# A change to a kernel

A Trainium2 kernel in raw Bass. Each change is traced through the code before it is run; then its result is given, and at the end why.

## The inputs

The reference program's inputs, by name, type and shape:

~~~text
x: float32 [6250, 256]
src: int32 [100000]
dst: int32 [100000]
L0_gnn_W0: float32 [256, 256]
L0_gnn_b0: float32 [256]
L0_gnn_g0: float32 [256]
L0_gnn_beta0: float32 [256]
L0_gnn_W1: float32 [256, 256]
L0_gnn_b1: float32 [256]
L0_gnn_g1: float32 [256]
L0_gnn_beta1: float32 [256]
L0_mix_w_qkv: float32 [768, 256, 5]
L0_mix_bn_gamma: float32 [768]
L0_mix_bn_beta: float32 [768]
L0_mix_w_dw: float32 [768, 1, 5]
L0_mix_w_pw: float32 [768, 32, 1]
L0_mix_w_res: float32 [256, 512, 1]
L0_mix_b_res: float32 [256]
L0_ffn_W_fx: float32 [256, 512]
L0_ffn_b_fx: float32 [512]
L0_ffn_W_x: float32 [256, 512]
L0_ffn_b_x: float32 [512]
L0_ffn_W_slice: float32 [64, 64]
L0_ffn_b_slice: float32 [64]
L0_ffn_W_q: float32 [64, 64]
L0_ffn_W_k: float32 [64, 64]
L0_ffn_W_v: float32 [64, 64]
L0_ffn_W_out: float32 [512, 256]
L0_ffn_b_out: float32 [256]
L0_ffn_temperature: float32 [1, 8, 1, 1]
~~~

## The kernel

This version passes the check below. Parts that the changes do not touch are left out, as marked.

~~~python
import concourse.bass as bass
from concourse import mybir
from contextlib import ExitStack
F32 = mybir.dt.float32
BF16 = mybir.dt.bfloat16
I32 = mybir.dt.int32
U16 = mybir.dt.uint16
ALU = mybir.AluOpType
ACT = mybir.ActivationFunctionType
AX = mybir.AxisListType
N, D = 6250, 256
P = 128
PT, NT = 125, 50
# ... lines 14 to 30 left out
ROUND = 16
PACK = 4
RG = 4
UNR = 5
NM = NT
HALVES = 2 * NSL // ROUND
AHEAD = 2
XR = 4
SLOTS = 2 * (NM - 1) + 13
CH3 = 3 * D
NG = 16
H, HD, G = 8, 64, 64
HG = H * G
LN_EPS = 1e-5
MAXN = 0.9999899864196777
ATANH_MAXN = 6.102372169494629
PARTS = (slice(0, 112), slice(112, PT))
def rows_dma(eng, dst, src, sem):
    for p in PARTS:
        eng.dma_start(dst[p], src[p]).then_inc(sem, 16)
# ... lines 51 to 61 stand in the diff
        return (4,), (5,)
    return ((0,), (1,)) if back else ((2,), (3,))
Y_FIRST_BANKS = (0, 1), (2, 3)
STATS = {"totals": 1, "turns": 2, "ranked": 3, "means": 4, "mu": 5, "gram": 6, "off": 7, "cw": 9, "bnsums": 10, "ends": 11}
FOLD = {"bx": 1, "lb": 2, "wx": 3, "wc": 5}
FED = {"tok": 1, "osT": 2, "attn": 3}
GROUPS = [4] * 10 + [3, 2, 2, 1, 1, 1]
assert sum(GROUPS) == NT
STAGES = ("W", "N", "M", "L", "D", "C", "Q", "V", "X", "Z", "R", "S", "B", "H", "T", "U", "O")
AFTER = {"O": "W", "T": "U", "H": "T", "B": "H", "X": "Z", "D": "C", "L": "D", "M": "L", "N": "M", "W": "N", "R": "S", "Q": "V"}
PE_COST = {"O": 1.2, "W": 1.6, "L": 2.1, "D": 0.6, "H": 1.6, "T": 0.6}
DVE_COST = {"N": 1.6, "M": 1.4, "X": 1.9, "Z": 1.0, "S": 1.3, "V": 1.3, "B": 0.45, "U": 0.5, "R": 0.2, "Q": 0.4}
X1_RING, BASE_RING, XL_RING = 3, 3, 3
EVEN_UNTIL = 215
EVEN_PACE = 4
def second_layer_plan():
    starts = [sum(GROUPS[:g]) for g in range(len(GROUPS))]
    group_of = [g for g, n in enumerate(GROUPS) for _ in range(n)]
    at, nxt, plan = {}, {st: 0 for st in STAGES}, []
    counts = {st: len(GROUPS) if st in "SRVQ" else NT for st in STAGES}
# ... lines 82 to 149 left out
    def link(self, ins):
        ins.then_inc(self.sem, 1)
        self.count += 1
        self.eng.wait_ge(self.sem, self.count)
# ... lines 154 to 191 left out
def gps_kernel(nc, a, out):
    ctx = ExitStack()
    with ctx:
        def sb(name, shape, dt=F32):
            return ctx.enter_context(nc.sbuf_tensor(name, shape, dt))
# ... lines 197 to 205 left out
        whole = sb("whole", [P, 3 * NT * 257])
        nodes_all = whole[:, 0:NT * D]
        nodes = nodes_all[0:PT, :].rearrange("p (t c) -> p t c", c=D)
# ... lines 209 to 218 left out
        arena_a = sb("arena_a", [P, 4750])
        arena_b = sb("arena_b", [P, 16 * 257 + 2 * GRP * PT])
        def carve(arena, at, shape, dt=F32, parts=P):
# ... lines 222 to 224 left out
            words = n if dt in (F32, I32) else (n + 1) // 2
# ... lines 226 to 234 left out
        e_src, o = carve(arena_a, o, [EQ], I32, PT)
        code, o = carve(arena_a, o, [EQ], I32, PT)
        reach, _ = carve(arena_a, o - EQ, [NGRP], I32, NT)
# ... lines 238 to 241 left out
        s_dst, o = carve(arena_a, 0, [NGA], I32)
        s_row, o = carve(arena_a, o, [NSL])
        assert o <= 2 * NCK * P - 2 * (NQ // PACK)
        slot_row, o = carve(arena_a, 2 * NCK * P, [NSL], I32, 1)
        need_row, o = carve(arena_a, o, [2, NQ], U16, 1)
        tile_row, o = carve(arena_a, o, [NQ], F32, 1)
        pack_row, _ = carve(arena_a, 2 * NCK * P - 2 * (NQ // PACK), [NQ // PACK], I32, 1)
# ... lines 249 to 269 left out
        split_i = keys.bitcast(I32)
        gam, o = carve(arena_b, 16 * 257 + 2 * GRP * PT - 2 * D, [D], F32, PT)
        bet, o = carve(arena_b, o, [D], F32, PT)
        ident = sb("ident", [P, P])
        perm = sb("perm", [NT, NT])
        rank_cols = sb("rank_cols", [NT, 3])
        ones = sb("ones", [P, P])
        iota_row = sb("iota_row", [P, PT])
        bin_id = sb("bin_id", [P, NT + 1])
        counts = sb("counts", [P, NT + 1])
        bins_i = sb("bins_i", [P, 2, NT + 1], I32)
        tile_cols = sb("tile_cols", [NT, 6])
        pair_end, last_step, first_less, tile_quads, idle_before = (tile_cols[:, k:k + 1] for k in (0, 2, 3, 4, 5))
        lane = sb("lane", [P, 1], I32)
        block_id = sb("block_id", [P, NCK], I32)
        sign = sb("sign", [P, 7])
        sign_b = sb("sign_b", [P, 3, NCK])
        flip = sb("flip", [P, 6])
        flip_b = sb("flip_b", [P, 4, NCK])
        ones3 = sb("ones3", [3, P], BF16)
        lnst = sb("lnst", [PT, NT, 6])
        mean = sb("mean", [PT, NT])
        cols = sb("cols", [PT, 4, NT])
        wT = [sb(f"w{l}T", [P, 2, D]) for l in range(2)]
        gbias3 = [sb(f"gbias3_{l}", [3, D], BF16) for l in range(2)]
# ... lines 295 to 312 left out
        y_ring, wa = carve(big, NT * 257 + HIN * 257, [Y_PARTS * Y_PART, D], F32, PT)
# ... lines 314 to 324 left out
        e_tmp, wa = carve(big, NT * 257 + 6 * 5 * D, [2, EQ], I32, PT)
# ... lines 326 to 376 left out
        assert o <= 4750
        m_out, _ = carve(arena_b, 16 * 257 + 2 * GRP * PT - 4 * D, [4, D])
        x2_all = mixo
        tok, o = carve(arena_b, 0, [4, 257])
        tokT, o = carve(arena_b, o, [2, HG])
        osT = tokT.rearrange("p a b -> p (a b)")[0:HD, :].rearrange("p (h c) -> p h c", c=P)
        stok, o = carve(arena_b, o, [HG], F32, HD)
        attnT = stok
        qT, o = carve(arena_b, o, [HG], F32, HD)
        kT, o = carve(arena_b, o, [HG], F32, HD)
        vv, o = carve(arena_b, o, [HG], F32, HD)
        attn, o = carve(arena_b, o, [HG], F32, HD)
        assert o <= 16 * 257 + 2 * GRP * PT - 4 * D
        w_small = sb("w_small", [P, 4, HD])
        b_x8 = sb("b_x8", [H, HD])
        b_x8T = sb("b_x8T", [HD, H])
        b_sl = sb("b_sl", [3, G])
        inv_temp = sb("inv_temp", [P, H])
        lbias3 = sb("lbias3", [3, HG], BF16)
# ... lines 396 to 402 stand in the diff
        xl_shift = fac
        order_row = sb("order_row", [1, NT], I32)
        ps = ctx.enter_context(nc.psum_tensor("ps", [P, 8, 512], F32))
        sems = {}
        def s(name):
            if name not in sems:
                sems[name] = sem(name)
            return sems[name]
        sort_buf = {}
        at = 1 + sum(range(1, 8))
        for level in range(8, 18):
            sort_buf[level] = ((at + 1) % 2, (at + 1 + level - 7) % 2)
            at += 1 + (level - 7) + 7
        def run_halves(v, width, gap):
            g = v[:, 0:width].rearrange("p (g c) -> p g c", c=2 * gap)
            return g[:, :, 0:gap], g[:, :, gap:2 * gap]
        def tile_numbers(engine):
            held = {}
            def tile_of(k):
# ... lines 422 to 429 left out
        def y_all_stored(engine):
            for j in range(Y_PARTS):
                engine.wait_ge(s(f"y_stored{j}"), 32 * len(range(j, NT // Y_PART, Y_PARTS)))
# ... lines 433 to 441 left out
        def _(sp):
            sp.dma_start(e_src, a["src"].rearrange("(p c) -> p c", c=EQ)).then_inc(s("edges_loaded"), 16)
            sp.dma_start(code, a["dst"].rearrange("(p c) -> p c", c=EQ)).then_inc(s("edges_loaded"), 16)
            for k in range(5):
                rows_dma(sp, nodes[:, 10 * k:10 * k + 10, :], x_d[:, 10 * k:10 * k + 10, :], s(f"nodes_back{k}"))
# ... lines 447 to 467 left out
            def store_xn(k):
                sp.wait_ge(s("xn_ready"), 10 * (k + 1))
                rows_dma(sp, xn_d[:, 10 * k:10 * k + 10, :], nodes[:, 10 * k:10 * k + 10, :], s("xn_stored"))
            def store_y(k):
                sp.wait_ge(s("xw_kept"), Y_PART * (k + 1))
                rows_dma(sp, table_d[0][:, Y_PART * k:Y_PART * (k + 1), :],
                         y_ring[:, Y_PART * (k % Y_PARTS):Y_PART * (k % Y_PARTS + 1), :], s(f"y_stored{k % Y_PARTS}"))
# ... lines 475 to 478 left out
            def tell_landed(l, grp):
# ... lines 480 to 482 left out
                sp.sem_inc(s("landed"), GRP)
# ... lines 484 to 487 left out
            def free_slots(l, first):
                _, quads_before = nc.values_load_multi_w_load_instructions(
                    free_row[0:1, l, first:first + 16], [mybir.EngineType.SP], min_val=1, max_val=2 * NQ,
                    skip_runtime_bounds_check_because="a sum of clamped counts, held to one or more by a maximum before it is stored")
                return quads_before
            for first in range(0, NGRP - RG, 16):
                quads_before = free_slots(0, first)
                for grp in range(first, min(first + 16, NGRP - RG)):
                    tell_landed(0, grp + 1)
                    sp.wait_ge(s("agg_made"), quads_before[grp - first])
                    sp.sem_inc(s("slots_free"), 1)
# ... lines 499 to 510 left out
            for first in range(0, NGRP - RG, 16):
                quads_before = free_slots(1, first)
                for grp in range(first, min(first + 16, NGRP - RG)):
                    tell_landed(1, grp + 1)
                    sp.wait_ge(s("agg_made"), quads_before[grp - first])
                    sp.sem_inc(s("slots_free"), 1)
# ... lines 517 to 534 left out
            sp.wait_ge(s("xn_stored"), 160)
            y_all_stored(sp)
            first_rows_stored(sp)
        @block.gpsimd
        def _(pool):
            po = Order(pool, s("pool_order"))
            iota = dict(base=0, channel_multiplier=0, allow_small_or_imprecise_dtypes=True)
            po.link(pool.memset(keys, PADKEY))
            po.link(pool.iota(bin_id[:, :], [[1, NT + 1]], **iota))
            po.link(pool.memset(ones[:, :], 1.0))
            po.link(pool.memset(ones3[:, :], 1.0))
            po.link(pool.memset(ident[:, :], 0.0))
            po.link(pool.affine_select(out=ident[:, :], in_=ident[:, :], compare_op=ALU.not_equal, fill=1.0, base=0,
                                       pattern=[[-1, P]], channel_multiplier=1))
            po.link(pool.iota(iota_row[:, :], [[1, PT]], **iota))
            po.link(pool.iota(tcmp, [[1, NSL]], **iota))
            po.link(pool.memset(minus_p, -float(P)))
            po.link(pool.memset(counts[:, 0:1], 0.0))
            po.link(pool.iota(lane[:, :], [[0, 1]], base=0, channel_multiplier=1))
            po.link(pool.iota(block_id[:, :], [[1, NCK]], base=0, channel_multiplier=0))
# ... lines 555 to 560 stand in the diff
            def gather_group(l, grp):
                slot = grp % RG
                if grp >= RG:
                    pool.wait_ge(s("slots_free"), (grp - RG + 1) + (NGRP - RG) * l)
                for k in range(GRP):
                    n = grp * GRP + k
                    pool.indirect_dma_start(
                        gat[:, GRP * slot + k, 0:D], None, table[l],
                        bass.IndirectOffsetOnAxis(ap=s_dst[:, n:n + 1], axis=0)).then_inc(s(f"gathered{slot}"), 16)
            for l in range(2):
                if l == 0:
                    pool.wait_ge(s("dst_ready"), 1)
                    pool.wait_ge(s("ring_free"), 1)
                    y_all_stored(pool)
                else:
                    pool.wait_ge(s("ring_free"), 2)
                    first_rows_stored(pool)
                for grp in range(NGRP):
                    gather_group(l, grp)
        @block.scalar
        def _(act):
            ao = Order(act, s("act_order"))
            act.wait_ge(s("bins_ready"), 1)
            act.wait_ge(s("consts_set"), 1)
            for t in range(1, SUMMED):
                ins = act.activation(counted, bin_f, ACT.Relu, bias=bin_id[0:PT, t:t + 1], scale=-1.0, accum_out=counts[0:PT, t:t + 1])
                ao.link(ins)
            act.sem_inc(s("counts_ready"), 1)
            act.wait_ge(s("var_ready"), 1)
            act.activation(cols[:, 1, :], cols[:, 0, :], ACT.Sqrt).then_inc(s("std_ready"), 1)
            for l in range(2):
# ... lines 592 to 609 stand in the diff
                    act.wait_ge(s("xw_made"), t - 1)
                act.activation(yT_ring[:, 2 * (t % 2):2 * (t % 2) + 2, :],
                               ps[:, banks[t % len(banks)], 0:2 * PT].rearrange("p (k c) -> p k c", k=2), ACT.Copy).then_inc(s("xwT_ready"), 1)
            def keep_y(t, banks):
                act.wait_ge(s("xw_made"), t + 1)
                part = t // Y_PART
                if part >= Y_PARTS and t % Y_PART == 0:
                    act.wait_ge(s(f"y_stored{part % Y_PARTS}"), 32 * (part // Y_PARTS))
                act.activation(y_ring[:, t % (Y_PARTS * Y_PART), :], ps[0:PT, banks[t % len(banks)], 0:D], ACT.Copy).then_inc(s("xw_kept"), 1)
            def keep_tiles(level, back):
                if (level, back) in Y_TILES:
                    first, stop = Y_TILES[level, back]
                    turned, made = y_banks(level, back)
                    for t in range(first, stop + 1):
                        if t < stop:
# ... lines 625 to 636 stand in the diff
            act.activation(muT.unsqueeze(2), ps[:, 3, 0:2 * P].rearrange("p (k c) -> p k c", k=2)[:, :, 0:1], ACT.Copy).then_inc(s("mu_ready"), 1)
            for level in range(8, 18):
                gap = 1 << (level - 8)
                blocks = NCK - 1 if level <= 14 else NCK
                for k in range(2):
                    act.wait_ge(s("runs_turned"), 2 * (level - 8) + k + 1)
                    width = (4 if k == 0 else blocks - 4) * P
                    if level == 17 and k == 0:
                        continue
                    src = ps[:, k, 0:width] if level == 17 else run_halves(ps[:, k, :], width, gap)[1]
                    dst = upper if level == 17 else upper[:, 2 * P * k:2 * P * k + width // 2].rearrange("p (g c) -> p g c", c=gap)
                    act.activation(dst, src, ACT.Copy).then_inc(s("upper_out"), 1)
# ... lines 649 to 664 stand in the diff
                    act.activation(cov, ps[:, 6:8, 0:D], ACT.Copy, scale=1.0 / N).then_inc(s("cov_ready"), 1)
                    act.wait_ge(s("stats_made"), STATS["off"])
                    act.activation(off_row, ps[0:1, 5, 2 * P:4 * P], ACT.Copy).then_inc(s("off_ready"), 1)
                if level == 14:
                    act.wait_ge(s("bnvar_ready"), 1)
                    act.activation(prod[:, 1, :], prod[:, 0, :], ACT.Sqrt).then_inc(s("bnstd_ready"), 1)
            act.wait_ge(s("halves_split"), 1)
            act.activation(split_f, split_i[:, 1, 0:(NCK - 1) * P], ACT.Copy).then_inc(s("halves_ready"), 1)
            act.wait_ge(s("mixw_ready"), 1)
            act.wait_ge(s("mw_ready"), 5)
            act.wait_ge(s("pairs_made"), 1)
            for dst, src in ((wqkv_w_flat, wqkv_flat), (wblock_w_flat, wblock_flat), (wres_w_flat, wres_flat), (bres_w, bres), (qbias_w, qbias3)):
                act.activation(dst, src, ACT.Copy).then_inc(s("weights_moved"), 1)
            for l in range(2):
                def first_half(grp):
                    for k in range(GRP // 2):
                        act.activation(away_b[:, k, :], iota_row[:, :], ACT.Abs, bias=s_row[:, grp * GRP + k:grp * GRP + k + 1])
                def onehots(grp, rest=False, l=l):
                    made = (grp - RG + 1) * (GRP // QS) + NQ * l
# ... lines 684 to 686 left out
                    for k in range(GRP // 2 if rest else 0, GRP):
                        ins = act.activation(far[:, k, :], iota_row[:, :], ACT.Abs, bias=s_row[:, grp * GRP + k:grp * GRP + k + 1])
                    ao.link(ins)
                    ao.link(act.activation(onehot[:, GRP * (grp % RG):GRP * (grp % RG + 1), :], far, ACT.Relu, scale=-1.0, bias=ones[:, 0:1]))
                    act.sem_inc(s("onehot_ready"), 1)
# ... lines 692 to 696 left out
                def mix_slot(i, l=l):
# ... lines 698 to 708 left out
                    if t is not None:
                        act.wait_ge(s("o_ready"), g(t) + 1)
                        ao.link(act.activation(junk[:, 0:2 * D], o_ring[:, t % 2, :], ACT.Square, accum_out=c(t, 3)))
                        act.sem_inc(s("on2_ready"), 1)
# ... lines 713 to 720 left out
                    if t is not None:
                        act.wait_ge(s("s_made"), g(t) + 1)
                        ao.link(act.activation(cat[:, t % 3, CH3:].rearrange("p (a b) -> p a b", a=2), ps[0:PT, 0:2, 0:CH3 // 2], ACT.Copy))
                        act.sem_inc(s("s_kept"), 1)
                        ao.link(act.activation(junk[:, CH3:], cat[:, t % 3, CH3:], ACT.Square, accum_out=c(t, 1)))
                        act.sem_inc(s("norms2_ready"), 1)
                    t = at_slot(i, 12)
                    if t is not None:
                        act.wait_ge(s("ft_kept"), g(t) + 1)
                        ao.link(act.activation(junk[:, 0:D], ft[:, t % 2, :], ACT.Square, accum_out=nf2[:, g(t):g(t) + 1]))
# ... lines 731 to 740 left out
                    if t is not None:
# ... lines 742 to 745 left out
                        act.sem_inc(s("relu_done"), 1)
# ... lines 747 to 771 left out
                def first_steps(half):
# ... lines 773 to 775 left out
                    for g in range(len(FIRST_GROUPS)):
                        if VAR_HALF[g] + 1 == half:
                            ts = first_group(g)
                            act.wait_ge(s("var_ready"), g + 2)
                            act.activation(cols[:, 1, ts], cols[:, 0, ts], ACT.Sqrt).then_inc(s("std_ready"), 1)
# ... lines 781 to 787 left out
                def factor_root():
                    act.wait_ge(s("norm2_ready"), 2)
                    ao.link(act.activation(mean[:, :], fac[:, :], ACT.Sqrt))
                    act.activation(nf2[:, :], mean[:, :], ACT.Tanh).then_inc(s("ftanh_ready"), 1)
# ... lines 792 to 828 left out
                def second_step(st, k):
# ... lines 830 to 838 left out
                    if st in ("S", "V"):
                        ts = group_tiles(k)
                        act.wait_ge(s("var_ready"), ROOTS[st, k])
                        act.activation(cols[:, 1, ts], cols[:, 0, ts], ACT.Sqrt).then_inc(s("std_ready"), 1)
# ... lines 843 to 847 left out
                    if st == "C":
# ... lines 849 to 851 left out
                        act.activation(xl_ring[:, k % XL_RING, 0:D], acc[:, k, 0:D], ACT.Identity,
                                       bias=xl_shift[:, k:k + 1], scale=cols[:, 2, k:k + 1]).then_inc(s("xl_ready"), 1)
# ... lines 854 to 864 left out
                if l == 0:
# ... lines 866 to 871 left out
                    for half in range(LAST_HALF + 1):
                        if half < SLOTS:
                            mix_slot(half)
                        if half == SLOTS:
                            act.sem_inc(s("mix_tiles_done"), 1)
# ... lines 877 to 908 left out
            act.activation(attn, attn, ACT.Exp, scale=HD ** -0.5).then_inc(s("exp_done"), 1)
# ... lines 910 to 919 left out
        def _(pe):
# ... lines 921 to 962 left out
            def turn_tile(t, banks):
                pe.wait_ge(s("xn_ready"), t + 1)
                if t >= len(banks):
                    pe.wait_ge(s("xwT_ready"), t - len(banks) + 1)
                for k in range(2):
                    mm = pe.transpose(ps[:, banks[t % len(banks)], k * PT:(k + 1) * PT], nodes[:, t, k * P:(k + 1) * P], ident[0:PT, 0:PT])
# ... lines 969 to 976 left out
            def y_tiles(first, stop, turned, made):
                for t in range(first, stop + 1):
                    if t < stop:
                        turn_tile(t, turned)
                    if t > first:
# ... lines 982 to 989 left out
            y_tiles(0, Y_FIRST, *Y_FIRST_BANKS)
            pe.wait_ge(s("xw_kept"), Y_FIRST)
# ... lines 992 to 997 left out
            def gram_tiles(level, back):
                for t in range(*GRAM_TILES[level, back]):
# ... lines 1000 to 1004 left out
            def channel_sums():
                pe.wait_ge(s("centred_used"), NT)
                pe.sem_inc(s("stats_made"), 1)
# ... lines 1008 to 1096 left out
            for l in range(2):
# ... lines 1098 to 1191 left out
                def set_up(tick):
                    if tick == 0:
# ... lines 1194 to 1196 left out
                        pe.transpose(ps[0:NT, 1, 0:PT], nf2[:, :], ident[0:PT, 0:PT]).then_inc(s("ranks_turned"), 1)
# ... lines 1198 to 1332 left out
        def _(dve):
# ... lines 1334 to 1350 left out
            link(dve.scalar_tensor_tensor(out=bin_f, in0=quot, scalar=-float(NT), in1=e_src, op0=ALU.mult, op1=ALU.add))
            dve.sem_inc(s("bins_ready"), 1)
# ... lines 1353 to 1355 left out
            for t in range(SUMMED, NT):
                link(dve.tensor_scalar(eq_ring[2 + t % 2], bin_b, float(t), 0.0, ALU.is_lt, ALU.add, accum_out=counts[0:PT, t:t + 1]))
            do.mark(dve.memset(counts[0:PT, NT:NT + 1], float(EQ)))
            do.wait()
            dve.sem_inc(s("counts_ready"), 1)
            def take_ranks():
# ... lines 1362 to 1365 left out
                do.mark(dve.tensor_copy(held, ps[:, 7, 0:NT + 1]))
                do.mark(dve.memset(to_tile[:, 0:1], 0.0))
                do.wait()
                do.mark(dve.tensor_tensor(to_tile[:, 1:SUMMED], held[:, 1:SUMMED], held[:, 0:SUMMED - 1], ALU.subtract))
                do.mark(dve.tensor_copy(to_tile[:, SUMMED:NT + 1], held[:, SUMMED:NT + 1]))
                do.wait()
                link(dve.tensor_tensor(size, to_tile[:, 1:NT + 1], to_tile[:, 0:NT], ALU.subtract))
                link(dve.scalar_tensor_tensor(out=order, in0=size, scalar=64.0, in1=bin_id[:, 0:NT], op0=ALU.mult, op1=ALU.add))
                link(dve.tensor_tensor(less, order.unsqueeze(1).to_broadcast([P, NT, NT]), order.unsqueeze(2).to_broadcast([P, NT, NT]), ALU.is_lt))
                link(dve.tensor_reduce(rank, less, AX.X, ALU.add))
                dve.sem_inc(s("ranks_ready"), 1)
                for t in range(NT):
                    if t >= EQ_RING:
                        dve.wait_ge(s("eq_used"), t - EQ_RING + 1)
                    dve.tensor_scalar(eq_ring[t % EQ_RING], bin_b, float(t), rank[0:PT, t:t + 1], ALU.is_equal, ALU.mult).then_inc(s("eq_made"), 1)
                    if t == EQ_RING:
                        dve.wait_ge(s("stats_made"), STATS["turns"])
                        do.mark(dve.tensor_copy(rank_cols[:, 0:2].unsqueeze(2), ps[0:NT, 6, 0:2 * P].rearrange("p (k c) -> p k c", c=P)[:, :, 0:1]))
                        do.mark(dve.tensor_copy(rank_cols[:, 2:3], lane[0:NT, :]))
# ... lines 1385 to 1390 stand in the diff
                link(dve.tensor_scalar(bin_i, bin_i, 20, None, ALU.logical_shift_left))
                link(dve.tensor_tensor(keys.bitcast(I32)[0:PT, 0, 0:EQ], bin_i, code, ALU.bitwise_or))
                dve.sem_inc(s("keys_made"), 1)
                dve.wait_ge(s("stats_made"), STATS["ranked"])
                do.mark(dve.tensor_copy(sizes[:, 0, :], ps[:, 7, 0:NT]))
                do.mark(dve.tensor_copy(order_row[:, 0:NT], ps[0:1, 7, P:P + NT]))
                do.wait()
            def exchange(lo, up, out_lo, out_up):
                do.mark(dve.tensor_tensor(out_lo, lo, up, ALU.min))
                do.mark(dve.tensor_tensor(out_up, lo, up, ALU.max))
                do.wait()
            def split3(dst, src, n, split=split, split_bf=split_bf):
                part = [split_bf[:, k, 0:n] for k in range(3)]
                link(dve.tensor_copy(part[0], src))
                link(dve.tensor_tensor(split[:, 0, 0:n], src, part[0], ALU.subtract))
                link(dve.tensor_copy(part[1], split[:, 0, 0:n]))
                link(dve.tensor_tensor(split[:, 1, 0:n], split[:, 0, 0:n], part[1], ALU.subtract))
                link(dve.tensor_copy(part[2], split[:, 1, 0:n]))
                link(dve.tensor_scalar(split[:, 2, 0:n], part[0], ident[0:3, 0:1], None, ALU.mult))
                link(dve.scalar_tensor_tensor(out=split[:, 3, 0:n], in0=part[1], scalar=ident[0:3, 1:2], in1=split[:, 2, 0:n], op0=ALU.mult, op1=ALU.add))
                link(dve.scalar_tensor_tensor(out=dst, in0=part[2], scalar=ident[0:3, 2:3], in1=split[:, 3, 0:n], op0=ALU.mult, op1=ALU.add))
            def mean_var(ts=slice(0, NT)):
                mean_e, m2_e, mean_o, m2_o = (lnst[:, ts, k] for k in (1, 2, 4, 5))
                d0, d1, d2, d3 = (cols[:, k, ts] for k in range(4))
                link(dve.tensor_tensor(d0, mean_e, mean_o, ALU.add))
                link(dve.tensor_tensor(d1, mean_e, mean_o, ALU.subtract))
                link(dve.tensor_scalar(mean[:, ts], d0, 0.5, None, ALU.mult))
                link(dve.tensor_tensor(d3, m2_e, m2_o, ALU.add))
                link(dve.scalar_tensor_tensor(out=d0, in0=d1, scalar=0.25, in1=d1, op0=ALU.mult, op1=ALU.mult))
                link(dve.scalar_tensor_tensor(out=d1, in0=d3, scalar=1.0 / D, in1=d0, op0=ALU.mult, op1=ALU.add))
                dve.tensor_scalar(d0, d1, LN_EPS, None, ALU.add).then_inc(s("var_ready"), 1)
            for t in range(NT):
                if t % 10 == 0:
                    dve.wait_ge(s(f"nodes_back{t // 10}"), 32)
                do.mark(dve.bn_stats(lnst[:, t:t + 1, :], nodes[:, t:t + 1, :]))
# ... lines 1426 to 1439 stand in the diff
            for j in range(6):
                link(dve.transpose(pw_turned[:, j, :], pw_stage[:, j, :]))
# ... lines 1442 to 1464 stand in the diff
            for level in range(1, 8):
                gap = 1 << (level - 1)
                lo, up = run_halves(keys[:, cur, :], width, gap)
                cur = 1 - cur
                exchange(lo, up[:, :, ::-1], *run_halves(keys[:, cur, :], width, gap))
                while gap > 1:
                    gap //= 2
                    lo, up = run_halves(keys[:, cur, :], width, gap)
                    cur = 1 - cur
                    exchange(lo, up, *run_halves(keys[:, cur, :], width, gap))
# ... lines 1475 to 1480 stand in the diff
                for t in range(*GRAM_TILES[level, back]):
                    if t == 0:
                        dve.wait_ge(s("mu_ready"), 1)
                    dve.wait_ge(s("xn_ready"), t + 1)
                    if t >= HIN:
                        dve.wait_ge(s("centred_used"), t - HIN + 1)
                    dve.scalar_tensor_tensor(out=hin[:, t % HIN, 0:D], in0=nodes[:, t, :], scalar=fac[:, t:t + 1],
                                             in1=mu[0:PT, :], op0=ALU.mult, op1=ALU.subtract).then_inc(s("centred"), 1)
            def centre_sums():
                dve.wait_ge(s("mu_ready"), 2)
                dve.wait_ge(s("off_ready"), 1)
                link(dve.tensor_tensor(muT, muT, offT, ALU.add))
                dve.wait_ge(s("stats_made"), STATS["off"] + 1)
                dve.wait_ge(s("cov_ready"), 1)
                dve.tensor_tensor(cov, cov, ps[:, 4:6, 0:D], ALU.subtract).then_inc(s("cov_ready"), 1)
                for k in range(2):
                    link(dve.tensor_scalar(prod[:, 2 + k, :], wqkv[:, k, :], muT[:, k:k + 1], None, ALU.mult))
            def weigh_sums():
                dve.wait_ge(s("stats_made"), STATS["cw"])
                for k in range(2):
                    link(dve.tensor_tensor(halves(prod[:, k, :]), ps[:, 4 + 2 * k:6 + 2 * k, 0:CH3 // 2], halves(wqkv[:, k, :]), ALU.mult))
                dve.sem_inc(s("prods_ready"), 1)
            def take_sums():
                dve.wait_ge(s("stats_made"), STATS["bnsums"])
                link(dve.tensor_scalar(halves(prod[:, 2, :]), ps[:, 6:8, 0:CH3 // 2], 1.0, None, ALU.mult))
                dve.tensor_scalar(halves(prod[:, 0, :]), ps[:, 4:6, 0:CH3 // 2], LN_EPS, None, ALU.add).then_inc(s("bnvar_ready"), 1)
            def invert(half):
                dve.wait_ge(s("bnstd_ready"), 1)
                c = slice(half * CH3 // 2, (half + 1) * CH3 // 2)
                link(dve.reciprocal(prod[:, 3, c], prod[:, 1, c]))
# ... lines 1511 to 1513 left out
            def scaled_weights():
                link(dve.tensor_tensor(prod[:, 2, :], bn_bet, prod[:, 2, :], ALU.subtract))
# ... lines 1516 to 1518 left out
                dve.sem_inc(s("mixw_ready"), 1)
# ... lines 1520 to 1532 left out
            for level in range(8, 18):
# ... lines 1534 to 1545 left out
                dve.sem_inc(s("runs_sorted"), 1)
# ... lines 1547 to 1559 left out
                dve.sem_inc(s("columns_merged"), 1)
                if level == 15:
# ... lines 1562 to 1566 left out
                    do.mark(dve.tensor_scalar(ceil_i, quads_to, float(P - 1), None, ALU.add))
# ... lines 1568 to 1573 left out
                    link(dve.tensor_tensor(quads[:, T], ceil_i[:, T], floor_i[:, 0:NT], ALU.subtract))
                    link(dve.tensor_tensor(quads[:, T], quads[:, T], held[:, T], ALU.mult))
                    do.mark(dve.tensor_scalar(ceil_i[:, T], quads[:, T], float(QS - 1), None, ALU.add))
                    do.mark(dve.tensor_tensor(held[:, 0:NT], floor_i[:, 0:NT], quads[:, T], ALU.add))
                    do.mark(dve.memset(held[:, NT:NT + 1], float(NGA)))
                    do.mark(dve.tensor_scalar(first7[:, T], floor_i[:, 0:NT], -float(GRP - 1), None, ALU.add))
# ... lines 1580 to 1584 left out
                    do.mark(dve.tensor_scalar(idle[:, T], bin_id[:, T], float(QUADS_A_TILE), None, ALU.mult))
                    do.mark(dve.memset(quads_to[:, NT:NT + 1], float(NQ)))
                    do.mark(dve.tensor_scalar(held, held, 1.0, None, ALU.max))
                    do.wait()
                    link(dve.tensor_tensor_scan(quads_to[:, NT - 1:0:-1], moved[:, NT:1:-1], idle[:, NT - 1:0:-1], float(NQ), ALU.add, ALU.min))
                    link(dve.tensor_tensor(idle[:, T], quads_to[:, T], quads_to[:, 0:NT], ALU.subtract))
# ... lines 1591 to 1593 left out
                    link(dve.tensor_scalar(quads_to, quads_to, float(QS), None, ALU.mult))
                    link(dve.tensor_tensor(last_by, quads_to, floor_i, ALU.subtract))
                    link(dve.tensor_tensor(moved[:, T], last_by[:, T], last_by[:, 0:NT], ALU.subtract))
                    link(dve.tensor_tensor(last_by[:, T], held[:, T], held[:, 0:NT], ALU.subtract))
                    dve.sem_inc(s("ends_ready"), 1)
                if level == 16:
# ... lines 1600 to 1602 left out
                    link(dve.tensor_scalar(reach, iota_row[0:NT, 0:NGRP], float(GRP), first_less, ALU.mult, ALU.subtract))
# ... lines 1604 to 1625 left out
            link(dve.tensor_scalar(s_dst, keys.bitcast(I32)[:, 1, 0:NGA], 8191, None, ALU.bitwise_and))
            dve.sem_inc(s("dst_ready"), 1)
# ... lines 1628 to 1632 left out
            do.mark(dve.tensor_scalar(tile_row, ps[0:1, 5, 0:NQ], float(NT - 1), None, ALU.min))
# ... lines 1634 to 1636 left out
            turned = ps[:, 2:4, :].rearrange("p a b -> p (a b)").bitcast(I32)[:, 0:width]
            dve.tensor_scalar(split_i[:, 1, 0:width], turned, 13, 8191, ALU.arith_shift_right, ALU.bitwise_and).then_inc(s("halves_split"), 1)
            for k in range(1, NPK):
                do.mark(dve.scalar_tensor_tensor(out=halved(pick[:, k, :]), in0=ps[:, 6:8, 0:NSL // 2], scalar=-float(k * P), in1=halved(place),
                                                 op0=ALU.add, op1=ALU.is_equal))
            do.wait()
            dve.sem_inc(s("picks_made"), 1)
# ... lines 1644 to 1653 left out
            for l in range(2):
                do.mark(dve.tensor_scalar(need_row[:, l, :], last_of_quad, float(NGA * l), None, ALU.add))
                do.mark(dve.tensor_scalar(free_row[:, l, :], ps[0:1, 3, 3 * P:3 * P + NGRP], 1.0, float(NQ * l), ALU.max, ALU.add))
# ... lines 1657 to 1659 left out
            dve.sem_inc(s("rows_ready"), 1)
# ... lines 1661 to 1665 left out
            dve.sem_inc(s("rows_ready"), 1)
# ... lines 1667 to 1669 left out
            for l in range(2):
# ... lines 1671 to 1696 left out
                def mix_slot(i, l=l):
# ... lines 1698 to 1711 left out
                    if nxt is not None:
                        dve.wait_ge(s(f"hin_loaded{nxt % 2}"), 16 * parity_count(nxt))
                        dve.tensor_scalar(hin_w[:, nxt % 2, :], hin_w[:, nxt % 2, :], fac[:, g(nxt):g(nxt) + 1], None, ALU.mult).then_inc(s("hin_ready"), 1)
# ... lines 1715 to 1721 left out
                    if t is not None:
                        dve.wait_ge(s("norms_ready"), g(t) + 1)
                        do.mark(dve.reciprocal(c(t, 7), c(t, 5)))
# ... lines 1725 to 1730 left out
                    if before is not None:
                        do.mark(dve.reciprocal(c(before, 17), c(before, 16)))
# ... lines 1733 to 1738 left out
                    if t is not None:
                        do.mark(dve.reciprocal(c(t, 10), c(t, 9)))
# ... lines 1741 to 1743 left out
                    if t is not None:
# ... lines 1745 to 1747 left out
                        link(dve.reciprocal(ev[:, 1, :], ev[:, 0, :]))
# ... lines 1749 to 1765 left out
                def take_mean(k):
                    dve.wait_ge(s("agg_added"), summed_by(k))
                    link(dve.tensor_scalar(rdeg[:, k:k + 1], acc[:, k, D:257], 1.0, None, ALU.max))
                    link(dve.reciprocal(rdeg[:, k:k + 1], rdeg[:, k:k + 1]))
# ... lines 1770 to 1772 left out
                    do.mark(dve.bn_stats(lnst[:, k, :], acc[:, k, 0:D]))
                def first_steps(half):
# ... lines 1775 to 1779 left out
                    for g in range(len(FIRST_GROUPS)):
# ... lines 1781 to 1783 left out
                        if VAR_HALF[g] + 2 == half:
                            ts = first_group(g)
                            dve.wait_ge(s("std_ready"), g + 2)
                            link(dve.reciprocal(cols[:, 2, ts], cols[:, 1, ts]))
                    for k in range(NT):
                        if Z_HALF[k] == half:
                            ht = acc[:, k, 0:D]
                            link(dve.scalar_tensor_tensor(out=ht, in0=ht, scalar=mean[:, k:k + 1], in1=gam, op0=ALU.subtract, op1=ALU.mult))
                            dve.scalar_tensor_tensor(out=ht, in0=ht, scalar=cols[:, 2, k:k + 1], in1=bet, op0=ALU.mult, op1=ALU.add).then_inc(s("z_ready"), 1)
                    if half in CLEAR_HALF:
                        clear_rows(CLEAR_HALF[half])
                def factor_rows():
                    dve.tensor_scalar(fac[:, :], nf2[:, :], 1e-30, None, ALU.max).then_inc(s("norm2_ready"), 1)
                    dve.wait_ge(s("ftanh_ready"), 1)
                    link(dve.tensor_scalar(nf2[:, :], nf2[:, :], MAXN, None, ALU.min))
                    link(dve.reciprocal(fac[:, :], mean[:, :]))
                    dve.tensor_tensor(nf2[:, :], nf2[:, :], fac[:, :], ALU.mult).then_inc(s("nf_ready"), 1)
                def set_up(tick):
                    if tick == 0:
                        dve.wait_ge(s("ffn_loaded"), 8 * 16)
                        link(dve.tensor_scalar(inv_temp[:, :], inv_temp[:, :], 0.1, 5.0, ALU.max, ALU.min))
                        link(dve.reciprocal(inv_temp[:, :], inv_temp[:, :]))
                    if tick == 1:
# ... lines 1807 to 1811 left out
                        dve.sem_inc(s("wc_ready"), 1)
# ... lines 1813 to 1818 left out
                    if tick == 3:
# ... lines 1820 to 1829 left out
                        dve.sem_inc(s("wc_ready"), 1)
                def second_step(st, k, tick):
# ... lines 1832 to 1839 left out
                    if st == "B":
                        dve.wait_ge(s("bank5_read"), BANK_READS["H", k])
                        do.mark(dve.bn_stats(lnst[:, k, :], row))
# ... lines 1843 to 1845 left out
                    if st in ("R", "Q"):
                        ts = group_tiles(k)
                        dve.wait_ge(s("std_ready"), ROOTS["S" if st == "R" else "V", k])
                        link(dve.reciprocal(cols[:, 2, ts], cols[:, 1, ts]))
                        if st == "Q":
                            dve.scalar_tensor_tensor(out=xl_shift[:, ts], in0=mean[:, ts], scalar=-1.0, in1=cols[:, 2, ts],
                                                     op0=ALU.mult, op1=ALU.mult).then_inc(s("xl_scaled"), 1)
                    if st == "Z":
                        link(dve.scalar_tensor_tensor(out=row, in0=row, scalar=mean[:, k:k + 1], in1=gam, op0=ALU.subtract, op1=ALU.mult))
                        dve.scalar_tensor_tensor(out=row, in0=row, scalar=cols[:, 2, k:k + 1], in1=bet, op0=ALU.mult, op1=ALU.add).then_inc(s("z_ready"), 1)
                    if st == "X":
# ... lines 1857 to 1865 left out
                        do.mark(dve.bn_stats(lnst[:, k, :], row))
# ... lines 1867 to 1870 left out
                    if st == "M":
# ... lines 1872 to 1874 left out
                        dve.tensor_tensor(each, logits, per_head(0).unsqueeze(3).to_broadcast([PT, 2, H // 2, G]), ALU.subtract).then_inc(s("shifted"), 1)
                    if st == "N":
                        dve.wait_ge(s("exp_done"), k + 1)
                        link(dve.tensor_reduce(per_head(1), each, AX.X, ALU.add))
                        link(dve.reciprocal(head8[:, k % 2, 2, :], head8[:, k % 2, 1, :]))
# ... lines 1880 to 1901 left out
            link(dve.reciprocal(rb[:, 1, :], rb[:, 0, :]))
            for j in range(4):
                link(dve.tensor_scalar(tok[:, j, :], ps[:, j, 0:257], rb[:, 1, j:j + 1], None, ALU.mult))
            dve.sem_inc(s("tail_fed"), 1)
# ... lines 1906 to 1910 left out
            dve.tensor_tensor(heads(attn), heads(ps[0:HD, 4, :]), mx.unsqueeze(2).to_broadcast([HD, H, G]), ALU.subtract).then_inc(s("shifted"), 1)
            dve.wait_ge(s("exp_done"), NT + 1)
            link(dve.tensor_reduce(head8[0:HD, 0, 1, :], heads(attn), AX.X, ALU.add))
            link(dve.reciprocal(head8[0:HD, 0, 2, :], head8[0:HD, 0, 1, :]))
# ... lines 1915 to 1935 left out
~~~

## The check

Each version is built for the chip and then run in the instruction-level simulator with its race detector on. The run must end, and the outputs must be finite and agree with the reference within bounds. A version can fail by a data race, a semaphore race, a deadlock, NaN or inf, wrong values, a read of memory that it has not written, or a refusal by the build. The simulator fills memory that was never written with NaN and refuses most reads of bytes that still belong to an earlier tile. The race detector takes semaphore waits and drains, with what follows from them, as order. Queue order serves between TensorE's matmuls and transposes, except in the row-tile case below; on another engine it does not order a compute instruction's write after an earlier compute instruction's read, whatever the distance. It also counts as data races, when nothing orders them, two engines on one PSUM bank and 32-partition quadrant, reads included; two matmuls from different row tiles of one tiling mode into one bank and quadrant; and two Pool instructions in which different Q7 cores both read or both write the same 16 partitions, the cores being counted from each operand's start partition. A wait on an engine's compute instruction covers its earlier compute instructions. Most reads of SBUF or PSUM bytes last written under another tensor's name are refused, padding included.

## Change 1, to the kernel above

~~~diff
--- before.py
+++ after.py
@@ -51,11 +51,10 @@
 GRAM_TILES = dict(zip([(level, back) for level in range(8, 14) for back in range(2)],
                       ((0, 1), (1, 6), (6, 8), (8, 13), (13, 16), (16, 21), (21, 25), (25, 30), (30, 35), (35, 40), (40, 45), (45, 50))))
 HIN = 6
-NORM_FIRST = 24
-NORM_TILES = dict(zip(GRAM_TILES, ((24, 28), (28, 32), (32, 36), (36, 40), (40, 44), (44, 48), (48, 50), (50, 50), (50, 50), (50, 50), (50, 50), (50, 50))))
-Y_FIRST, Y_PART, Y_PARTS = 18, 5, 4
-Y_ENDS = {(8, 0): 19, (8, 1): 21, (9, 0): 22, (9, 1): 24, (10, 0): 25, (10, 1): 27, (11, 0): 28, (11, 1): 30, (12, 0): 31, (12, 1): 33, (13, 0): 34,
-          (14, 0): 37, (14, 1): 41, (15, 0): 45, (15, 1): 47, (16, 0): 50}
+NORM_AHEAD, NORM_FIRST = 36, NT
+Y_FIRST, Y_PART, Y_PARTS = 20, 5, 4
+Y_ENDS = {(8, 0): 22, (8, 1): 25, (9, 0): 26, (9, 1): 29, (10, 0): 30, (10, 1): 33, (11, 0): 34, (11, 1): 37, (12, 0): 38, (12, 1): 41, (13, 0): 42,
+          (14, 0): 44, (14, 1): 46, (15, 0): 48, (15, 1): 50}
 Y_TILES = dict(zip(Y_ENDS, zip([Y_FIRST] + list(Y_ENDS.values()), Y_ENDS.values())))
 def y_banks(level, back):
     if level <= 13:
@@ -396,7 +395,7 @@
         head8 = sb("head8", [PT, 2, 3, H])
         fac = sb("fac", [PT, NT])
         nf2 = sb("nf2", [PT, NT])
-        few = sb("few", [PT, NT], I32)
+        few = sb("few", [PT, NT])
         sm = sb("sm", [PT, 6, 20])
         rb = sb("rb", [P, 2, 4])
         rdeg = sb("rdeg", [PT, NT])
@@ -555,6 +554,39 @@
             po.link(pool.iota(place[:, 0:(NSL // P) * P], [[0, NSL // P], [1, P]], base=0, channel_multiplier=-1, allow_small_or_imprecise_dtypes=True))
             po.link(pool.iota(place[:, (NSL // P) * P:NSL], [[1, NSL % P]], base=0, channel_multiplier=-1, allow_small_or_imprecise_dtypes=True))
             pool.sem_inc(s("consts_set"), 1)
+            def row_factors():
+                rstd, shift = lnst[:, :, 0], lnst[:, :, 1]
+                c0, c1, c2, c3 = (cols[:, k, :] for k in range(4))
+                pool.wait_ge(s("inverses_ready"), 1)
+                po.link(pool.scalar_tensor_tensor(out=shift, in0=mean[:, :], scalar=-1.0, in1=rstd, op0=ALU.mult, op1=ALU.mult))
+                pool.sem_inc(s("shift_ready"), 1)
+                po.link(pool.tensor_tensor(c3, rstd, rstd, ALU.mult))
+                po.link(pool.scalar_tensor_tensor(out=c2, in0=c0, scalar=-LN_EPS, in1=c3, op0=ALU.add, op1=ALU.mult))
+                po.link(pool.tensor_scalar(c0, c2, float(D), 1e-30, ALU.mult, ALU.max))
+                pool.sem_inc(s("norm2_ready"), 1)
+                pool.wait_ge(s("xnorm_ready"), 1)
+                po.link(pool.tensor_scalar(c2, c1, MAXN, None, ALU.min))
+                po.link(pool.tensor_scalar(c0, c2, 1.0, None, ALU.add))
+                po.link(pool.tensor_scalar(c3, c2, -1.0, 1.0, ALU.mult, ALU.add))
+                pool.sem_inc(s("log_args"), 1)
+                po.link(pool.tensor_tensor(few[:, :], c2, c2, ALU.mult))
+                po.link(pool.tensor_scalar(nf2[:, :], few[:, :], 1.0 / 13, 1.0 / 11, ALU.mult, ALU.add))
+                for k in (9, 7, 5, 3, 1):
+                    po.link(pool.tensor_tensor(nf2[:, :], nf2[:, :], few[:, :], ALU.mult))
+                    po.link(pool.tensor_scalar(nf2[:, :], nf2[:, :], 1.0 / k, None, ALU.add))
+                po.link(pool.tensor_tensor(nf2[:, :], nf2[:, :], c2, ALU.mult))
+                po.link(pool.tensor_scalar(few[:, :], c2, 0.2, None, ALU.is_lt))
+                po.link(pool.tensor_tensor(nf2[:, :], nf2[:, :], few[:, :], ALU.mult))
+                po.link(pool.tensor_scalar(few[:, :], few[:, :], -1.0, 1.0, ALU.mult, ALU.add))
+                pool.wait_ge(s("inverses_ready"), 2)
+                pool.wait_ge(s("logs_ready"), 2)
+                po.link(pool.tensor_tensor(c0, c0, c3, ALU.subtract))
+                po.link(pool.tensor_scalar(c0, c0, 0.5, None, ALU.mult))
+                po.link(pool.tensor_tensor(c0, c0, few[:, :], ALU.mult))
+                po.link(pool.tensor_tensor(c0, c0, nf2[:, :], ALU.add))
+                po.link(pool.tensor_tensor(fac[:, :], c0, lnst[:, :, 2], ALU.mult))
+                pool.sem_inc(s("fac_ready"), 1)
+            row_factors()
             pool.wait_ge(s("prods_ready"), 1)
             po.link(pool.iota(chunk_row, [[1, NSL]], base=1, channel_multiplier=0, allow_small_or_imprecise_dtypes=True))
             pool.sem_inc(s("consts_set"), 1)
@@ -592,18 +624,20 @@
                 act.wait_ge(s("gw_turned"), l + 1)
                 for k in range(2):
                     act.activation(wT[l][:, k, :], ps[:, 4 + l, k * D:(k + 1) * D], ACT.Copy).then_inc(s("gw_ready"), 1)
+            def normalize(first, stop):
+                for t in range(first, stop):
+                    act.activation(nodes[:, t, :], nodes[:, t, :], ACT.Identity, bias=lnst[:, t, 1:2], scale=lnst[:, t, 0:1]).then_inc(s("xn_ready"), 1)
+            act.wait_ge(s("shift_ready"), 1)
             act.wait_ge(s("norm2_ready"), 1)
             act.activation(cols[:, 1, :], cols[:, 0, :], ACT.Sqrt).then_inc(s("xnorm_ready"), 1)
+            normalize(0, NORM_AHEAD)
+            act.wait_ge(s("log_args"), 1)
+            act.activation(cols[:, 0, :], cols[:, 0, :], ACT.Ln).then_inc(s("logs_ready"), 1)
+            act.activation(cols[:, 3, :], cols[:, 3, :], ACT.Ln).then_inc(s("logs_ready"), 1)
             for b in range(5):
                 act.wait_ge(s("mw_turned"), b + 1)
                 dst = wqkv_flat[:, b * 512:(b + 1) * 512] if b < 3 else wres_flat[:, (b - 3) * 512:(b - 2) * 512]
                 act.activation(dst, ps[:, b, :], ACT.Copy).then_inc(s("mw_ready"), 1)
-            act.wait_ge(s("log_args"), 1)
-            act.activation(cols[:, 0, :], cols[:, 0, :], ACT.Ln).then_inc(s("logs_ready"), 1)
-            act.activation(cols[:, 3, :], cols[:, 3, :], ACT.Ln).then_inc(s("logs_ready"), 1)
-            def normalize(first, stop):
-                for t in range(first, stop):
-                    act.activation(nodes[:, t, :], nodes[:, t, :], ACT.Identity, bias=lnst[:, t, 1:2], scale=lnst[:, t, 0:1]).then_inc(s("xn_ready"), 1)
             def keep_turned(t, banks):
                 act.wait_ge(s("xw_turned"), t + 1)
                 if t >= 2:
@@ -625,12 +659,13 @@
                             keep_turned(t, turned)
                         if t > first:
                             keep_y(t - 1, made)
-            for t in range(NORM_FIRST):
-                normalize(t, t + 1)
-                if 0 <= t - 2 < Y_FIRST:
-                    keep_turned(t - 2, Y_FIRST_BANKS[0])
-                if 0 <= t - 3 < Y_FIRST:
-                    keep_y(t - 3, Y_FIRST_BANKS[1])
+            for t in range(Y_FIRST + 1):
+                if t < NORM_FIRST - NORM_AHEAD:
+                    normalize(NORM_AHEAD + t, NORM_AHEAD + t + 1)
+                if t < Y_FIRST:
+                    keep_turned(t, Y_FIRST_BANKS[0])
+                if t > 0:
+                    keep_y(t - 1, Y_FIRST_BANKS[1])
             act.wait_ge(s("stats_made"), STATS["means"])
             act.activation(mu, ps[:, 0, 0:D], ACT.Copy, scale=1.0 / PT).then_inc(s("mu_ready"), 1)
             act.wait_ge(s("stats_made"), STATS["mu"])
@@ -649,16 +684,12 @@
                 if level == 17:
                     break
                 keep_tiles(level, 0)
-                if level <= 13:
-                    normalize(*NORM_TILES[level, 0])
                 for k in range(2):
                     act.wait_ge(s("columns_turned"), 2 * (level - 8) + k + 1)
                     width = (4 if k == 0 else blocks - 4) * P
                     dst = upper[:, 2 * P * k:2 * P * k + width // 2].rearrange("p (g c) -> p g c", c=P // 2)
                     act.activation(dst, run_halves(ps[:, 2 + k, :], width, P // 2)[1], ACT.Copy).then_inc(s("upper_out"), 1)
                 keep_tiles(level, 1)
-                if level <= 13:
-                    normalize(*NORM_TILES[level, 1])
                 if level == 13:
                     act.wait_ge(s("stats_made"), STATS["gram"])
                     act.activation(offT.unsqueeze(2), ps[:, 6:8, D:257], ACT.Copy, scale=1.0 / N).then_inc(s("off_ready"), 1)
@@ -1385,6 +1416,12 @@
                         do.wait()
                         link(dve.tensor_scalar(perm[:, :], iota_row[0:NT, 0:NT], rank_cols[:, 1:2], None, ALU.is_equal))
                         dve.sem_inc(s("perm_made"), 1)
+                    if t == 1:
+                        dve.wait_ge(s("std_ready"), 1)
+                        dve.reciprocal(lnst[:, :, 0], cols[:, 1, :]).then_inc(s("inverses_ready"), 1)
+                    if t == NT - 10:
+                        dve.wait_ge(s("xnorm_ready"), 1)
+                        dve.reciprocal(lnst[:, :, 2], cols[:, 1, :]).then_inc(s("inverses_ready"), 1)
                 dve.wait_ge(s("eq_used"), NT)
                 bin_halves = bin_i.rearrange("p (k c) -> p k c", k=2)
                 link(dve.tensor_scalar(bin_halves, ps[0:PT, 0:2, 0:EQ // 2], 1024.0, None, ALU.add))
@@ -1426,14 +1463,6 @@
             do.wait()
             mean_var()
             take_ranks()
-            dve.wait_ge(s("std_ready"), 1)
-            rstd, shift = lnst[:, :, 0], lnst[:, :, 1]
-            link(dve.reciprocal(rstd, cols[:, 1, :]))
-            link(dve.scalar_tensor_tensor(out=shift, in0=mean[:, :], scalar=-1.0, in1=rstd, op0=ALU.mult, op1=ALU.mult))
-            c0, c1, c2, c3 = (cols[:, k, :] for k in range(4))
-            link(dve.tensor_tensor(c3, rstd, rstd, ALU.mult))
-            link(dve.scalar_tensor_tensor(out=c2, in0=c0, scalar=-LN_EPS, in1=c3, op0=ALU.add, op1=ALU.mult))
-            dve.tensor_scalar(c0, c2, float(D), 1e-30, ALU.mult, ALU.max).then_inc(s("norm2_ready"), 1)
             dve.wait_ge(s("consts_set"), 1)
             dve.wait_ge(s("small_loaded"), 6 * 16)
             link(dve.memset(wblock, 0.0))
@@ -1442,23 +1471,6 @@
             for g in range(4):
                 r = slice(32 * g, 32 * g + 32)
                 link(dve.tensor_tensor(wblock[r, :, r], pw_turned[r, :, :], dw_stage[r, :, 2:3].to_broadcast([32, 6, 32]), ALU.mult))
-            dve.wait_ge(s("xnorm_ready"), 1)
-            link(dve.tensor_scalar(c2, c1, MAXN, None, ALU.min))
-            link(dve.tensor_scalar(c0, c2, 1.0, None, ALU.add))
-            dve.tensor_scalar(c3, c2, -1.0, 1.0, ALU.mult, ALU.add).then_inc(s("log_args"), 1)
-            dve.wait_ge(s("logs_ready"), 2)
-            link(dve.tensor_tensor(c0, c0, c3, ALU.subtract))
-            link(dve.tensor_scalar(fac[:, :], c0, 0.5, None, ALU.mult))
-            link(dve.tensor_tensor(c3, c2, c2, ALU.mult))
-            link(dve.tensor_scalar(c0, c3, 1.0 / 13, 1.0 / 11, ALU.mult, ALU.add))
-            for k in (9, 7, 5, 3, 1):
-                link(dve.tensor_tensor(c0, c0, c3, ALU.mult))
-                link(dve.tensor_scalar(c0, c0, 1.0 / k, None, ALU.add))
-            link(dve.tensor_tensor(c0, c0, c2, ALU.mult))
-            link(dve.tensor_scalar(few[:, :], c2, 0.2, None, ALU.is_lt))
-            link(dve.copy_predicated(fac[:, :], few[:, :], c0))
-            link(dve.reciprocal(c3, c1))
-            link(dve.tensor_tensor(fac[:, :], fac[:, :], c3, ALU.mult))
             width = (NCK - 1) * P
             cur = 1
             link(dve.tensor_scalar(keys[:, cur, 0:width], keys[:, 0, 0:width], sign[:, 0:1], None, ALU.mult))
@@ -1475,6 +1487,7 @@
             dve.wait_ge(s("mw_turned"), 3)
             link(dve.memset(hin[:, :, D:257], 1.0))
             dve.wait_ge(s("xn_ready"), 1)
+            dve.wait_ge(s("fac_ready"), 1)
             dve.tensor_scalar(hin[:, 0, 0:D], nodes[:, 0, :], fac[:, 0:1], None, ALU.mult).then_inc(s("scaled"), 1)
             halves = lambda ap: ap.rearrange("p (a b) -> p a b", a=2)
             def centre_tiles(level, back):
~~~

### Trace

1. The hunks in diff order:
 - Constants: NORM_AHEAD=36, NORM_FIRST=50, Y_FIRST 18 to 20, a new Y_ENDS without (16,0), and NORM_TILES gone.
 - `few` goes from I32 to F32.
 - Pool gains `row_factors` (lnst, cols, nf2, few, fac; semaphores inverses_ready, shift_ready, fac_ready, norm2_ready, log_args).
 - ACT normalizes 36 tiles and takes both Ln before the five mw copies out of banks 0-4.
 - The first y loop is rewritten (banks 0-3), and the normalize calls inside the levels go.
 - DVE gains reciprocals at t=1 and t=40 of the rank loop, loses two factor blocks, and gains a wait on fac_ready.

2. Does a tile lose its normalization? `normalize(0, NORM_AHEAD)` covers 0..35. The loop `for t in range(Y_FIRST + 1)` normalizes 36+t while t<14: tile 36 at t=0, 43 at t=7, 49 at t=13. Together these are 50 increments of xn_ready, once each, in ACT order. All of NORM_TILES is therefore replaced.

3. Y pipeline.
 - At t=0 ACT keeps turned tile 0. At t=1 it keeps turned 1 and y 0. At t=10 it keeps turned 10 (needs xw_made 9) and y 9. At t=20 it keeps only y 19.
 - PE turns t, then makes t-1. Turning t needs xwT_ready t-1, already given at ACT step t-2. `pe.wait_ge(s("xw_kept"), Y_FIRST)` asks for 20, and ACT gives exactly 20.
 - Ring: 4*5=20 tiles, so tiles 0..19 need no store. Tile 20, now in (8,0), waits y_stored0>=32. That comes from store_y(0), which waits xw_kept>=5.
 - xn_ready is now full by step 13, so store_xn cannot hold SP longer for want of a tile.
 - Later ends run 22, 25, 26 ... 42, 44, 46, 48, 50. The last range is 48..50 in (15,1), banks 0 and 1 as that key had before. Tile 45 is part 9 and waits y_stored1>=64, the stores of parts 1 and 5. The counts agree.

4. Does ring growth in the first phase reach live data? Slots 18 and 19 end at word NT*257+1542+5120 = NT*257+6662, below e_tmp at NT*257+7680. They used to be written from (8,0) on. What sits under them earlier is in lines left out. The copies still follow ACT's wait for mw_turned 5.

5. Pool's operands.
 - `pool.wait_ge(s("inverses_ready"), 1)` is met by DVE's reciprocal at t=1. It follows `mean_var` and all the linked bn_stats, so mean, cols 0 and lnst column 1 are finished and read out.
 - ACT read cols 0 for its Sqrt before std_ready 1, which DVE waited for before inverses_ready. Pool's write of c0 is therefore ordered after that read.
 - ACT overwrites cols 1 only after norm2_ready, which follows DVE's read of it through inverses_ready.
 - Every Pool compute step uses po.link, so read-after-write on Pool has its wait. All operands start at partition 0 in SBUF, which suits GpSimd and keeps each core on its own partitions.

6. Second stage.
 - Pool reads c1 after xnorm_ready, then writes c2, c0 and c3 and raises log_args. ACT's two Ln overwrite c0 and c3. Meanwhile Pool touches only few, nf2 and c2.
 - `pool.wait_ge(s("logs_ready"), 2)` precedes the subtraction. inverses_ready 2 covers lnst column 2, written by DVE at t=40.
 - ACT reads lnst columns 0 and 1 while DVE writes column 2. These are different bytes.

7. Can the waits form a ring?
 - DVE at t=1 needs std_ready. ACT gives it after var_ready 1, issued before take_ranks.
 - DVE at t=40 needs xnorm_ready, which needs ACT past gw_turned 1 and 2 and Pool's norm2_ready. Pool needs only inverses_ready 1.
 - Where PE turns the gw weights relative to the eq products is left out. The printed lines show no cycle. Banks 4 and 5 are apart from the bin sums in 0 and 1.
 - ACT's Ln needs log_args, raised before Pool waits for inverses_ready 2, so that pair closes.
 - Pool raised consts_set before `row_factors`, and next it waits for prods_ready as before.

8. Arithmetic. The blend gives poly*few + 0.5*(ln(1+c)-ln(1-c))*(1-few), then multiplies by 1/xnorm. c is at most 0.99999, so 1-c is positive and both logs are finite; the polynomial is finite. The old copy_predicated chose the same two values. An F32 mask of 1 or 0 suits the multiplication, and no copy_predicated on it is printed. xnorm is at least 1e-15, so the reciprocal is finite.

9. Semaphore reuse. norm2_ready now takes its first increment from Pool and its second from DVE in `factor_rows`. That DVE code is after the wait on fac_ready, hence after Pool's increment and after ACT's wait for 1 (fac_ready depends on xnorm_ready). Both inverses_ready increments are DVE's, the second gated by xnorm_ready. shift_ready and fac_ready each have one printed increment.

10. Readers of fac, nf2 and cols. DVE waits for fac_ready before `hin[:, 0, 0:D]`, and its later uses follow. PE and ACT uses follow through scaled or centred where printed. Old readers of lnst 0 and 1 on ACT now have shift_ready, which also covers the reciprocal.

11. PSUM banks 0 and 1.
 - Formerly the first xn_ready came after all five mw copies on ACT, so `pe.wait_ge(s("xn_ready"), t + 1)` also protected banks 0 and 1 from turn_tile(0) and turn_tile(1). Now xn_ready reaches 36 before `act.activation(dst, ps[:, b, :], ACT.Copy)`. Could PE write bank 0 while ACT reads it?
 - turn_tile has no other wait for t<2. Banks 2 and 3 remain ordered by xwT_ready, which follows the copies.
 - The copies raise mw_ready, a semaphore PE can wait on. Whether PE waits for it before y_tiles lies in the lines left out (921-962, 982-989). The Trainium skill's PSUM page makes same-bank, same-quadrant access by two engines a collision, so this place depends on that wait or another that covers the copies. The printed lines neither give it nor exclude it.

12. Operand legality. tensor_tensor, tensor_scalar and scalar_tensor_tensor on Pool use SBUF fp32 only. The Trainium skill calls GpSimd slower for elementwise work. It does not say that scalar_tensor_tensor is refused there.

13. Weighing. Tile counts, ring reuse, scratch reuse, blend and semaphore order all close. The riskiest access is turn_tile(0) and turn_tile(1) into banks 0 and 1 against ACT's mw copies. It closes with a PE wait that covers those copies, such as one on mw_ready, in unprinted lines; otherwise it would be a bank race on every schedule. The next risk is PE's gw position (deadlock). No fault is established on the printed lines, so a pass is forecast with moderate confidence.

Verdict before the run: it passes the check (chance of passing: 57 in 100).

### Result

The version was refused by the build.

~~~text
ValueError: I-2021: Engine Pool is invalid for TensorScalarPtr instruction. Must be DVE. A scalar_tensor_tensor runs only on the Vector engine (DVE), and the compiler refuses the program. Use nc.vector.scalar_tensor_tensor
  line 1946, in kernel: gps_kernel(nc, args, out)
  line 537, in gps_kernel: @block.gpsimd
  line 589, in _: row_factors()
  line 561, in row_factors: po.link(pool.scalar_tensor_tensor(out=shift, in0=mean[:, :], scalar=-1.0, in1=rstd, op0=ALU.mult, op1=ALU.mult))
~~~

## Trying a fix

The build's I-2021 names Engine Pool and a TensorScalarPtr instruction: a scalar_tensor_tensor runs only on the Vector engine. Its traceback ends at line 561, where `row_factors`, called at line 589, issues `pool.scalar_tensor_tensor(out=shift, ...)`. Change 1 moved this form over from the DVE block, where it was legal. SBUF fp32 operands do not make the instruction legal on Pool. The same form stands three calls later, where `c2` becomes (`c0` - `LN_EPS`) * `c3`, and it would be refused next. A repair that keeps both products on Pool has to supply them with instructions that Pool takes. A `tensor_scalar` followed by a `tensor_tensor`, each under `po.link`, does so at the same places. Moving the products back to DVE would need further handshakes and would undo part of the move.

~~~diff
--- before.py
+++ after.py
@@ -559,8 +559,10 @@
                 c0, c1, c2, c3 = (cols[:, k, :] for k in range(4))
                 pool.wait_ge(s("inverses_ready"), 1)
-                po.link(pool.scalar_tensor_tensor(out=shift, in0=mean[:, :], scalar=-1.0, in1=rstd, op0=ALU.mult, op1=ALU.mult))
+                po.link(pool.tensor_scalar(shift, mean[:, :], -1.0, None, ALU.mult))
+                po.link(pool.tensor_tensor(shift, shift, rstd, ALU.mult))
                 pool.sem_inc(s("shift_ready"), 1)
                 po.link(pool.tensor_tensor(c3, rstd, rstd, ALU.mult))
-                po.link(pool.scalar_tensor_tensor(out=c2, in0=c0, scalar=-LN_EPS, in1=c3, op0=ALU.add, op1=ALU.mult))
+                po.link(pool.tensor_scalar(c2, c0, -LN_EPS, None, ALU.add))
+                po.link(pool.tensor_tensor(c2, c2, c3, ALU.mult))
                 po.link(pool.tensor_scalar(c0, c2, float(D), 1e-30, ALU.mult, ALU.max))
                 pool.sem_inc(s("norm2_ready"), 1)
~~~

No `scalar_tensor_tensor` is left on Pool, and each pair gives the same value with its intermediate linked. `shift_ready` and `norm2_ready` still follow the finished results, and no scratch is added. The new links raise only `pool_order`, which `Order` counts. Hidden behind the refusal may be the bank race of step 11, `turn_tile` against the copies that raise `mw_ready`, or a ring of waits through the left-out tensor code. These open points keep the forecast moderate. Chance of passing: 62 in 100.

The patched version passed the check.

The run confirms that the two `scalar_tensor_tensor` calls were the build's whole objection, although the message names only the first, and that no second fault that the check finds hid behind them; the patched version was not run on a chip. The patch cures the fault for the check. It keeps the row factors on Pool and gives up only the fused form: two more linked Pool instructions. No run tested either replacement alone. No other printed `pool.` line has this form.

## Why change 1 failed

The rule comes from the message alone: `scalar_tensor_tensor` exists only on the Vector engine, whatever the memory and dtype of its operands. Before the change both products were issued as `dve.` calls, which kept them legal. The build stops at the first refused call, so nothing after it was judged until the patched version was built and run.

On a chip. The build refuses this version, so no program exists and nothing reaches a chip.

The trace in hindsight. Step 12 went wrong. It named the instruction and had nothing that allows it on Pool, yet treated it as legal. The memory and dtype of the operands were checked, but not whether the instruction exists on Pool. The printed code gave a hint, though no proof: every other printed `scalar_tensor_tensor` is issued as `dve.`, and the two Pool calls are new, their Vector forms being deleted in the same diff. The Trainium skill's VectorE page also lists `scalar_tensor_tensor` among the instructions whose SBUF inputs the compiler back end compares, while its GPSIMD page speaks of `tensor_tensor`, `tensor_copy`, `iota` and `memset`.

Step 13 ranked PSUM and the order on PE as the main risks and left this operation out of the ranking. The patched version keeps `normalize(0, NORM_AHEAD)` ahead of the mw copies and passed with the race detector on, so the bank question of step 11 and the ring question of step 7 were no faults in the check. The tensor code that settles them is left out, so the printed lines do not show which wait orders the banks.

To carry over. When a change moves arithmetic from the Vector engine to Pool, check each instruction kind for the new engine as well as its operands; here the message confines `scalar_tensor_tensor` to DVE, while the patched version runs `tensor_tensor` and `tensor_scalar` on Pool.
